# A change to a kernel

A Trainium2 kernel in Tile. Each change is traced through the code before it is run; then its result is given, and at the end why.

## The inputs

The reference program's inputs, by name, type and shape:

~~~text
x: float32 [625, 1024]
src: int32 [20625]
dst: int32 [20625]
edge_type_8: int32 [20625]
L0_gnn_weight: float32 [8, 1024, 1024]
L0_gnn_root: float32 [1024, 1024]
L0_gnn_bias: float32 [1024]
L0_gnn_w_gate: float32 [2048, 1024]
L0_gnn_b_gate: float32 [1024]
L0_ffn_weight_int8: int8 [1024, 1024]
L0_ffn_weight_scale: float32 [1024, 1]
L0_ffn_bias: float32 [1024]
L1_gnn_W: float32 [1024, 1024]
L1_gnn_b: float32 [1024]
L1_ffn_router_w: float32 [1024, 8]
L1_ffn_w1: float32 [8, 1024, 256]
L1_ffn_b1: float32 [8, 256]
L1_ffn_w2: float32 [8, 256, 1024]
L1_ffn_b2: float32 [8, 1024]
L1_ffn_sw1: float32 [1024, 256]
L1_ffn_sb1: float32 [256]
L1_ffn_sw2: float32 [256, 1024]
L1_ffn_sb2: float32 [1024]
~~~

## The kernel

This version passes the check below. Parts that the changes do not touch are left out, as marked.

~~~python
from contextlib import ExitStack
import concourse.bass as bass
import concourse.tile as tile
from concourse import mybir
from concourse.masks import make_identity
from concourse._compat import with_exitstack
F32 = mybir.dt.float32
BF16 = mybir.dt.bfloat16
F32R = mybir.dt.float32r
I32 = mybir.dt.int32
I8 = mybir.dt.int8
AF = mybir.ActivationFunctionType
ALU = mybir.AluOpType
AX = mybir.AxisListType
PSUM = bass.MemoryType.PSUM
DRAM = bass.MemoryType.DRAM
N = 625
D = 1024
P = 125
P16 = 112
NT = N // P
KD = D // 128
HC = 512
R = 8
E = 20625
ET = E // P
LIMIT = 4095
PAIRS = ((0, 1), (2, 3))
EG = 11
BEFORE = 4096.0
YB = 8
NE = 8
NL = 3
F = 256
CAP = 196
CP = CAP // 2
EPS = 1e-5
MAGIC = 12582912.0
NN = N * N
ZC = 509
COLS = 48 * ZC
# ... lines 42 to 73 left out
):
    nc = tc.nc
    const = ctx.enter_context(tc.tile_pool(name="const", bufs=1))
    keep = ctx.enter_context(tc.tile_pool(name="keep", bufs=1))
    small = ctx.enter_context(tc.tile_pool(name="small", bufs=4))
    dram = ctx.enter_context(tc.tile_pool(name="dram", bufs=1, space=DRAM))
    ps_mm = ctx.enter_context(tc.tile_pool(name="ps_mm", bufs=4, space=PSUM))
    ps_tr = ctx.enter_context(tc.tile_pool(name="ps_tr", bufs=2, space=PSUM))
    ps_sm = ctx.enter_context(tc.tile_pool(name="ps_sm", bufs=2, space=PSUM))
    wts = ctx.enter_context(tc.tile_pool(name="wts", bufs=4))
    def after(d, earlier):
        for e in earlier:
            tc.add_manual_dep(
                d.ins,
                e.ins.name,
                mybir.DependencyInfo(mybir.DependencyClass.Sync, mybir.DependencyReason.DATA),
                reason="memory that indices choose",
            )
    def behind(d, earlier):
        tc.add_manual_dep(
            d.ins,
            earlier.ins.name,
            mybir.DependencyInfo(mybir.DependencyClass.NoSync, mybir.DependencyReason.DATA),
            reason="issue order",
        )
    def mm_tile():
        return ps_mm.tile([128, HC], F32, tag="mm", name="mm")
    queued = []
    def in_order(d):
        if queued:
            behind(d, queued[-1])
        queued.append(d)
        return d
    def spread(queue, o, i):
        return [queue.dma_start(o[a:b], i[a:b]) for a, b in ((0, P16), (P16, P))]
    def row_tile(pool, v, tag, queue=nc.sync):
        t = pool.tile([P, v.shape[0]], F32, tag=tag, name=tag)
        spread(queue, t, bass.AP(tensor=v.tensor, offset=v.offset, ap=[[0, P], [1, v.shape[0]]]))
        return t
    def w_chunk(pool, w, k0, c0, nk=4, cols=HC, chain=False):
        t = pool.tile([128, nk, cols], F32, tag="w", name="w")
        d = nc.sync.dma_start(
            t,
            w[k0 * 128 : (k0 + nk) * 128, c0 : c0 + cols].rearrange("(k p) n -> p k n", p=128),
        )
        if pool is wts or chain:
            in_order(d)
        return t
    def rsqrt(y, v, shape):
        s = small.tile(shape, F32, tag="rq_s", name="rq_s")
        nc.scalar.activation(s, v, AF.Sqrt)
        y0 = small.tile(shape, F32, tag="rq_y", name="rq_y")
        nc.vector.reciprocal(y0, s)
        t = small.tile(shape, F32, tag="rq_t", name="rq_t")
        nc.vector.tensor_mul(t, v, y0)
        nc.vector.tensor_mul(t, t, y0)
        nc.vector.tensor_scalar(t, t, -0.5, 1.5, op0=ALU.mult, op1=ALU.add)
        nc.vector.tensor_mul(y, y0, t)
    def ln_stats(mean_rstd, v):
        st = small.tile([P, 2, 6], F32, tag="ln_st", name="ln_st")
        for c in range(2):
            nc.vector.bn_stats(st[:, c, :], v[:, c * HC : (c + 1) * HC])
        mv = small.tile([P, 2], F32, tag="ln_mv", name="ln_mv")
        nc.vector.bn_aggr(mv, st.rearrange("p a b -> p (a b)"))
        nc.vector.tensor_copy(mean_rstd[:, 0:1], mv[:, 0:1])
        ve = small.tile([P, 1], F32, tag="ln_ve", name="ln_ve")
        nc.vector.tensor_scalar_add(ve, mv[:, 1:2], EPS)
        rsqrt(mean_rstd[:, 1:2], ve, [P, 1])
    def ln_apply(o, v, mean_rstd):
        return nc.vector.tensor_scalar(
            o, v, mean_rstd[:, 0:1], mean_rstd[:, 1:2], op0=ALU.subtract, op1=ALU.mult
        )
    def layernorm(o, v):
        mr = small.tile([P, 2], F32, tag="ln_mr", name="ln_mr")
        ln_stats(mr, v)
        return ln_apply(o, v, mr)
    def transposed(oT, c0, v, n, evacuate=None):
        for g in range(KD // 4):
            ps = ps_tr.tile([128, 4, 128], F32, tag="tr", name="tr")
            for k in range(4):
                f = (4 * g + k) * 128
                last = nc.tensor.transpose(ps[:, k, :n], v[:, f : f + 128], ident[:n, :n])
            o = oT[:, 4 * g : 4 * g + 4, c0 : c0 + n]
            if evacuate is None:
                nc.scalar.copy(o, ps[:, :, :n])
            else:
                evacuate(o, ps[:, :, :n])
        return last
    ident = const.tile([128, 128], F32, name="ident")
    make_identity(nc, ident)
    ones = const.tile([P, P], F32, name="ones")
    nc.vector.memset(ones, 1.0)
    ones_r = const.tile([P, 2], F32R, name="ones_r")
    nc.vector.tensor_copy(ones_r, ones[:, :2])
    tri = const.tile([P, P], F32, name="tri")
    nc.gpsimd.affine_select(
        tri, ones, pattern=[[1, P]], compare_op=ALU.is_gt, fill=0.0, base=0, channel_multiplier=-1
    )
    xT = keep.tile([128, KD, N], F32, name="xT")
    X = [keep.tile([P, D], F32, name=f"X{t}") for t in range(NT)]
    mr0 = [keep.tile([P, 2], F32, name=f"mr{t}") for t in range(NT)]
    rc = keep.tile([P, R, NT], F32, name="rc")
    deg = keep.tile([P, NT], F32, name="deg")
    btot_flat = keep.tile([128, NT * N], F32, name="btot")
    btot = btot_flat[:P, :].rearrange("p (k n) -> p k n", k=NT)
    tokens = dram.tile([N + 2 * CP, D], F32, name="tokens")
    total = dram.tile([N + 2 * CP, D], F32, name="total")
    key_rows = dram.tile([ET, P], F32, name="key_rows")
    convs = ctx.enter_context(ExitStack())
    yp = convs.enter_context(tc.tile_pool(name="yp", bufs=YB))
    units = ctx.enter_context(ExitStack())
    tp = units.enter_context(tc.tile_pool(name="tp", bufs=1))
    rows = units.enter_context(tc.tile_pool(name="rows", bufs=1))
    up = units.enter_context(tc.tile_pool(name="up", bufs=2))
    edges = ctx.enter_context(ExitStack())
    ep = edges.enter_context(tc.tile_pool(name="ep", bufs=1))
    ew = edges.enter_context(tc.tile_pool(name="ew", bufs=2))
    pe_last = None
    posted = []
    group = []
    counting = iter(())
    def on_pe(f, *args, **flags):
        nonlocal pe_last
        if pe_last is None:
            pe_last = f(*args, **flags)
        else:
            with tc.issue_after(pe_last.ins):
                pe_last = f(*args, **flags)
    def load_x(t):
        for d in spread(nc.sync, X[t], x[t * P : (t + 1) * P, :]):
            in_order(d)
    def weight_block(w, i, h):
        return w_chunk(wts, w, 4 * i, h * HC)
    load_x(NT - 1)
    root_w = [[weight_block(root, 0, 0), None], [None, None]]
    load_x(0)
    root_w[1][0] = weight_block(root, 1, 0)
    load_x(1)
    for i in range(2):
        root_w[i][1] = weight_block(root, i, 1)
    for t in range(2, NT - 1):
        load_x(t)
    if not exact:
        raw = ep.tile([P, 3, ET], I32, name="raw")
        for i, v in enumerate((src, dst, etype)):
            spread(nc.scalar, raw[:, i, :], v.rearrange("(p t) -> p t", p=P))
        zero = ep.tile([128, ZC], F32, name="zero")
        nc.vector.memset(zero, 0.0)
        table_rows = table.rearrange("(p c z) o -> p c (z o)", p=128, z=ZC)
        group = []
        def clear_table(c):
            group.append(
                in_order(
                    nc.sync.dma_start(
                        table_rows[:, c : c + 12, :], zero[:, None, :].to_broadcast([128, 12, ZC])
                    )
                )
            )
        clear_table(0)
        clear_table(12)
        fl = ep.tile([P, 3, ET], F32, name="fl")
        key = ep.tile([P, ET], F32, name="key")
        keyT = ep.tile([128, 2, P], F32, name="keyT")
        def make_keys():
            nc.vector.tensor_copy(fl, raw)
            nc.vector.scalar_tensor_tensor(
                key, fl[:, 0, :], float(N), fl[:, 1, :], op0=ALU.mult, op1=ALU.add
            )
            nc.vector.scalar_tensor_tensor(
                key, fl[:, 2, :], float(NN), key, op0=ALU.mult, op1=ALU.add
            )
            ps = ps_tr.tile([128, 4, 128], F32, tag="tr", name="tr")
            for i, n in enumerate((128, ET - 128)):
                nc.tensor.transpose(ps[:n, i, :P], key[:, i * 128 : i * 128 + n], ident[:P, :P])
                nc.vector.tensor_copy(keyT[:n, i, :], ps[:n, i, :P])
                for a, b in ((0, n // 16 * 16), (n // 16 * 16, n)):
                    if a < b:
                        nc.scalar.dma_start(key_rows[i * 128 + a : i * 128 + b, :], keyT[a:b, i, :])
        spare = ep.tile([P, EG], F32, name="spare")
        nc.gpsimd.iota(
            spare,
            pattern=[[P, EG]],
# ... lines 256 to 260 left out
        WM = (2 * EG - 1) * P
        wm = ep.tile([P, WM], F32, name="wm")
        nc.gpsimd.memset(wm, 1.0)
        nc.gpsimd.affine_select(
            wm,
            wm,
# ... lines 267 to 272 left out
        hits = ep.tile([P, ET], F32, name="hits")
        idx = ep.tile([P, ET], I32, name="idx")
        def count_edges():
            nonlocal group
            group_ = group
            last_sent = []
            for g in range(ET // EG):
                kr = ew.tile([P, EG * P], F32, tag="kr", name="kr")
                rows_g = key_rows[g * EG : (g + 1) * EG, :]
                d = nc.gpsimd.dma_start(
                    kr, bass.AP(tensor=rows_g.tensor, offset=rows_g.offset, ap=[[0, P], [1, EG * P]])
                )
                if g >= 3:
                    behind(d, last_sent[g - 3])
                for j in range(EG):
                    c = g * EG + j
                    junk = ep.tile([P, EG * P], F32, tag="junk", name="junk")
                    d = nc.vector.scalar_tensor_tensor(
                        junk,
                        kr,
                        key[:, c : c + 1],
                        wm[:, (EG - 1 - j) * P : (2 * EG - 1 - j) * P],
                        op0=ALU.is_equal,
                        op1=ALU.mult,
                        accum_out=hits[:, c : c + 1],
                    )
                    if posted:
                        behind(d, posted[-1])
                    yield
                s = slice(g * EG, (g + 1) * EG)
                first = ew.tile([P, EG], F32, tag="first", name="first")
                nc.vector.tensor_scalar(first, hits[:, s], BEFORE - 0.5, None, op0=ALU.is_lt)
                dd = ew.tile([P, EG], F32, tag="dd", name="dd")
                nc.vector.tensor_sub(dd, key[:, s], spare)
                nc.vector.tensor_mul(dd, dd, first)
                nc.vector.tensor_add(idx[:, s], dd, spare)
                sent = []
                for j in range(EG):
                    c = g * EG + j
                    d = nc.gpsimd.indirect_dma_start(
                        out=table,
                        out_offset=bass.IndirectOffsetOnAxis(ap=idx[:, c : c + 1], axis=0),
                        in_=hits[:, c : c + 1],
                        in_offset=None,
                        compute_op=ALU.add,
                    )
                    for other in sent:
                        tc.declare_no_dep(d.ins, other.ins, reason="keys of a group differ")
                    after(d, group_)
                    sent.append(d)
                group_ = sent
                last_sent.append(sent[-1])
            group = group_
    rel_b_row = row_tile(rows, rel_b, "row", nc.scalar)
    b_gate_row = row_tile(rows, b_gate, "row2", nc.scalar)
    sums = btot_flat[:, : 3 * len(PAIRS) * 4 * P].rearrange("p (s k n) -> p s k n", k=4, n=P)
    def block(t, i):
        return xT[:, 4 * i : 4 * i + 4, t * P : (t + 1) * P]
    def post(d):
        posted.append(d)
    def combine_rows(p):
        t0, t1 = PAIRS[p]
        s1, s2, s4 = (sums[:, 3 * p + i] for i in range(3))
        nc.vector.tensor_add(s1, block(t1, 0), block(t1, 1))
        nc.vector.tensor_sub(s2, s1, block(t0, 0))
        nc.vector.tensor_sub(block(t1, 0), block(t0, 0), block(t1, 0))
        post(nc.vector.tensor_sub(s4, block(t0, 1), s2))
    def combine_weights(b):
        t1, t2, t4 = (tp.tile([128, 4, HC], F32, tag=f"t{i}", name=f"t{i}") for i in (1, 2, 4))
        for o, v, w in ((t1, b[0][1], b[0][0]), (t2, b[1][1], t1), (t4, b[1][0], t2)):
            d = nc.vector.tensor_sub(o, v, w)
            if posted:
                behind(d, posted[-1])
        return t1, t2, t4
    def quarter(ps, lhs, rhs, start=True, stop=True):
        for k in range(4):
            last = nc.tensor.matmul(
                ps[:P, :], lhs[:, k], rhs[:, k], start=(start and k == 0), stop=(stop and k == 3)
            )
        return last
    paced = 0
    def go_on():
        nonlocal paced
        paced += 1
        for _ in range(2 if paced % 6 == 0 else 1):
            next(counting, None)
    def tile_alone(b, put, h):
        ps = mm_tile()
        for i in range(2):
            on_pe(quarter, ps, block(NT - 1, i), b[i][h], i == 0, i == 1)
            go_on()
        nc.scalar.copy(put(NT - 1, h), ps[:P, :])
    def tile_pair(b, ts, put, p, between=()):
        t0, t1 = PAIRS[p]
        s1, s2, s4 = (sums[:, 3 * p + i] for i in range(3))
        steps = iter(between)
        def product(lhs, rhs):
            ps = mm_tile()
            on_pe(quarter, ps, lhs, rhs)
            for f in next(steps, ()):
                f()
            go_on()
            return ps[:P, :]
        p1, u2, u3 = (up.tile([P, HC], F32, tag=f"u{i}", name=f"u{i}") for i in range(3))
        ps = product(block(t0, 0), b[0][0])
        nc.scalar.copy(p1, ps)
        ps = product(s2, ts[1])
        post(nc.vector.tensor_add(u2, ps, p1))
        ps = product(block(t0, 1), b[1][0])
        post(nc.vector.tensor_add(put(t0, 0), ps, p1))
        ps = product(block(t1, 0), b[0][1])
        post(nc.vector.tensor_add(u3, ps, u2))
        ps = product(s1, ts[0])
        post(nc.vector.tensor_add(put(t1, 1), ps, u3))
        post(nc.vector.tensor_add(u2, ps, u2))
        ps = product(block(t1, 1), ts[2])
        post(nc.vector.tensor_add(put(t1, 0), ps, u3))
        ps = product(s4, b[1][1])
        post(nc.vector.tensor_add(put(t0, 1), ps, u2))
    def last_weight(b):
        nc.vector.tensor_sub(b[0][1], b[1][1], b[0][1])
    def normed_tile(t):
        ln_stats(mr0[t], X[t])
        ln_apply(X[t], X[t], mr0[t])
    def turned_tile(t):
        on_pe(transposed, xT, t * P, X[t], P)
    def put_root(t, h):
        return X[t][:, h * HC : (h + 1) * HC]
    normed_tile(NT - 1)
    turned_tile(NT - 1)
    normed_tile(0)
    if not exact:
        make_keys()
    normed_tile(1)
    tile_alone(root_w, put_root, 0)
    turned_tile(0)
    turned_tile(1)
    combine_rows(0)
    root_t = combine_weights(root_w)
    tile_alone(root_w, put_root, 1)
    last_weight(root_w)
    for t in range(2, NT - 1):
        normed_tile(t)
    tile_pair(
        root_w, root_t, put_root, 0,
        [(), (), (), (), (lambda: turned_tile(2),), (lambda: turned_tile(3), lambda: combine_rows(1))],
    )
    tile_pair(root_w, root_t, put_root, 1)
    for t in range(NT):
        nc.vector.tensor_add(X[t], X[t], rel_b_row)
    ydram = [dram.tile([P, NT, D], F32, name=f"yd{r}") for r in range(R)]
    held = {}
    GATE_X = R
    def unit(r):
        nonlocal counting
        w = rel_w[r] if r < R else w_gate[D:]
        b = [[None, None], [None, None]]
        for h in range(2):
            for i in range(2):
                b[i][h] = weight_block(w, i, h)
                if r == 0 and not exact and i == 1:
                    clear_table(24 + 12 * h)
        if r == 0 and not exact:
            counting = count_edges()
        ys = {}
        def put(t, h):
            if t not in ys:
                ys[t] = yp.tile([P, D], F32, tag="y", name="y")
            return ys[t][:, h * HC : (h + 1) * HC]
        def send(ts):
            for t in ts:
                if r == GATE_X:
                    nc.vector.tensor_add(ys[t], ys[t], b_gate_row)
                if r < R - 1:
                    spread(nc.scalar, ydram[r][:, t, :], ys[t])
                elif r == GATE_X:
                    spread(nc.scalar, gate_x[:, t, :], ys[t])
        ts = combine_weights(b)
        for h in range(2):
            tile_alone(b, put, h)
        last_weight(b)
        send((NT - 1,))
        for p in range(len(PAIRS)):
            tile_pair(b, ts, put, p)
            send(PAIRS[p])
        held[r] = ys
    gate_x = dram.tile([P, NT, D], F32, name="gate_x")
    for r in (*range(R - 1), GATE_X, R - 1):
        unit(r)
    for _ in counting:
        pass
    act_last = nc.scalar.copy(rc[:, 0, :], ident[:P, :NT])
    edges.close()
    units.close()
    counts = table[: R * NN, :].rearrange("(r s d) o -> r s (d o)", r=R, s=N)
    bp = convs.enter_context(tc.tile_pool(name="bp", bufs=2))
    crp = convs.enter_context(tc.tile_pool(name="crp", bufs=1))
    hp = convs.enter_context(tc.tile_pool(name="hp", bufs=7))
    def apply_counts(r, h, a, y, pool):
        hs = slice(h * HC, (h + 1) * HC)
        if h == 0:
            one = (ones_r if a.dtype == F32R else ones)[:, :2]
            crow = pool.tile([1, N], F32, tag="crow", name="crow")
            for c0, c1 in ((0, 376), (375, N)):
                cn = ps_sm.tile([128, HC], F32, tag="sm", name="cn")
                for k in range(NT):
                    nc.tensor.matmul(
                        cn[:2, : c1 - c0], one, a[:, k, c0:c1], start=(k == 0), stop=(k == NT - 1)
                    )
                nc.vector.tensor_scalar_max(crow[:, c0:c1], cn[:1, : c1 - c0], 1.0)
        for t in range(NT):
            ps = mm_tile()
            for k in range(NT):
                lhs = a[:, k, t * P : (t + 1) * P]
                for part in y[k]:
                    last = nc.tensor.matmul(
                        ps[:P, :],
                        lhs,
                        part,
                        start=(k == 0 and part is y[k][0]),
                        stop=(k == NT - 1 and part is y[k][-1]),
                    )
            if h == 0 and t == 0:
                ct = ps_tr.tile([128, 4, 128], F32, tag="tr", name="tr")
                for j in range(NT):
                    nc.tensor.matmul(
                        ct[:P, 0, j : j + 1], crow[:, j * P : (j + 1) * P], ones[:1, :1]
                    )
                nc.vector.reciprocal(rc[:, r, :], ct[:P, 0, :NT])
            added = nc.vector.scalar_tensor_tensor(
                X[t][:, hs],
                ps[:P, :],
                rc[:, r, t : t + 1],
                X[t][:, hs],
                op0=ALU.mult,
                op1=ALU.add,
            )
        return last, added
    counted = {}
    def count_tiles(r):
        return counts[r].rearrange("(k p) d -> p k d", p=P)
    for r in range(R):
        for a, b in ((0, P16), (P16, P)):
            d = nc.gpsimd.dma_start(
                btot[a:b], count_tiles(r)[a:b], **({"accum_op": ALU.add} if r else {})
            )
            after(d, group)
    def load_counts(r):
        counted[r] = bp.tile([P, NT, N], F32 if exact else F32R, tag="b", name="b")
        for d in spread(nc.sync, counted[r].bitcast(F32), count_tiles(r)):
            after(in_order(d), group)
    def load_y(r, ks):
        for k in ks:
            y = yp.tile([P, D], F32, tag="y", name="y")
            for d in spread(nc.sync, y, ydram[r][:, k, :]):
                in_order(d)
            held.setdefault(r, {})[k] = y
    def use_counts(r):
        for h in range(2):
            halves = []
            for k in range(NT):
                y = held[r][k][:, h * HC : (h + 1) * HC]
                if exact:
                    halves.append([y])
                    continue
                hi = hp.tile([P, HC], F32R, tag="hi", name="hi")
                behind(nc.scalar.copy(hi, y), act_last)
                lo = hp.tile([P, HC], F32R, tag="lo", name="lo")
                nc.vector.tensor_sub(lo, y, hi.bitcast(F32))
                halves.append([lo, hi])
            with tc.issue_after(pe_last.ins):
                last, added = apply_counts(r, h, counted[r], halves, crp)
        return last, added
    order = [R - 1, *range(R - 1)]
    load_counts(order[0])
    load_counts(order[1])
    gate_w = [[weight_block(w_gate, i, h) for i in range(2)] for h in range(2)]
    for n, r in enumerate(order):
        if n + 1 < R:
            load_y(order[n + 1], range(YB - NT))
        pe_last, added = use_counts(r)
        if n + 1 < R:
            load_y(order[n + 1], range(YB - NT, NT))
        if n + 2 < R:
            load_counts(order[n + 2])
    convs.close()
    late = ctx.enter_context(tc.tile_pool(name="late", bufs=4))
    work = ctx.enter_context(tc.tile_pool(name="work", bufs=2))
    mp = ctx.enter_context(tc.tile_pool(name="mp", bufs=1))
    tail = ctx.enter_context(ExitStack())
    cp = tail.enter_context(tc.tile_pool(name="cp", bufs=1))
    gated = tail.enter_context(ExitStack())
    gp = gated.enter_context(tc.tile_pool(name="gp", bufs=1))
    def flat_tile(dt=F32):
        return gp.tile([128, NT * D], dt, tag="flat", name="flat")
    flat = flat_tile()
    uT = flat[:, : KD * N].rearrange("p (k n) -> p k n", k=KD)
    th, gx = [], []
    for t in range(NT):
        transposed(uT, t * P, X[t], P)
        th_flat = gp.tile([128, D], F32, name=f"th{t}")
        th.append(th_flat[:P, :])
        nc.scalar.activation(th[t], X[t], AF.Tanh)
        for d in spread(nc.sync, X[t], x[t * P : (t + 1) * P, :]):
            in_order(d)
    for t in range(NT):
        xn = work.tile([P, D], F32, tag="xn", name="xn")
        ln_apply(xn, X[t], mr0[t])
        nc.vector.tensor_sub(th[t], th[t], xn)
        nc.gpsimd.tensor_add(X[t], X[t], xn)
    def gate(t, h):
        hs = slice(h * HC, (h + 1) * HC)
        ps = mm_tile()
        for i in range(2):
            for k in range(4):
                last = nc.tensor.matmul(
                    ps[:P, :],
                    uT[:, 4 * i + k, t * P : (t + 1) * P],
                    gate_w[h][i][:, k, :],
                    start=(i == 0 and k == 0),
                    stop=(i == 1 and k == 3),
                )
        z = work.tile([P, HC], F32, tag="z", name="z")
        nc.vector.tensor_add(z, ps[:P, :], gx[t][:, hs])
        nc.vector.tensor_mul(z, z, th[t][:, hs])
        added = nc.vector.tensor_add(X[t][:, hs], z, X[t][:, hs])
        return last, added
    def raw_chunk():
        return late.tile([128, 4, HC], F32, tag="w", name="w").rearrange("p a b -> p (a b)")
# ... lines 602 to 609 left out
    for k in range(KD):
        nc.gpsimd.tensor_copy(wb[k // 4][:, k % 4, :], w8[:, k, :])
    q_bias_row = row_tile(work, q_bias, "row")
    am = gp.tile([P, NT], F32, name="am")
    dis = cp.tile([P, NT], F32, name="dis")
    for t in range(NT):
        gx_t = work.tile([P, D], F32, tag="gx", name="gx")
        for d in spread(nc.sync, gx_t, gate_x[:, t, :]):
            in_order(d)
        gx.append(gx_t)
        for h in range(2):
            with tc.issue_after(pe_last.ins):
                pe_last, added = gate(t, h)
        if t == 1:
            behind(nc.vector.tensor_reduce(deg, btot, AX.X, ALU.add), added)
            dm = small.tile([P, 1], F32, tag="dm", name="dm")
            nc.vector.tensor_reduce(dm, deg, AX.X, ALU.max)
            deg1 = cp.tile([P, NT], F32, name="deg1")
            nc.vector.tensor_scalar_add(deg1, deg, 1.0)
            rsqrt(dis, deg1, [P, NT])
            for k in range(NT):
                nc.vector.tensor_add(
                    btot[:, k, k * P : (k + 1) * P], btot[:, k, k * P : (k + 1) * P], ident[:P, :P]
                )
        if t == 3 and not exact:
            ps = ps_sm.tile([128, HC], F32, tag="sm", name="dmT")
            with tc.issue_after(pe_last.ins):
                pe_last = nc.tensor.transpose(ps[:P, :P], dm.to_broadcast([P, P]), ident[:P, :P])
            nc.vector.tensor_reduce(dmi, ps[:P, :P], AX.X, ALU.max)
        xq = th[t]
        layernorm(xq, X[t])
        nc.vector.tensor_reduce(am[:, t : t + 1], xq, AX.X, ALU.max, apply_absolute_value=True)
        if t < NT - 1:
            transposed(xT, t * P, xq, P)
            nc.gpsimd.tensor_add(X[t], X[t], q_bias_row)
    aT = cp.tile([P, NT * N], F32 if exact else F32R, tag="aT", name="aT")
    aT = aT.rearrange("p (k n) -> p k n", k=NT)
    with tc.issue_after(pe_last.ins):
        for k in range(NT):
            for j0, j1 in ((0, 4), (4, NT)):
                ps = ps_tr.tile([128, 4, 128], F32, tag="tr", name="tr")
                for j in range(j0, j1):
                    nc.tensor.transpose(
                        ps[:P, j - j0, :P], btot[:, k, j * P : (j + 1) * P], ident[:P, :P]
                    )
                nc.scalar.copy(aT[:, j0:j1, k * P : (k + 1) * P], ps[:P, : j1 - j0, :P])
        transposed(xT, (NT - 1) * P, th[NT - 1], P)
    am1 = small.tile([P, 1], F32, tag="am1", name="am1")
    nc.vector.tensor_reduce(am1, am, AX.X, ALU.max)
    ps = ps_sm.tile([128, HC], F32, tag="sm", name="amT")
    pe_last = nc.tensor.transpose(ps[:, :P], am1.to_broadcast([P, 128]), ident[:P, :P])
    xs_scale = small.tile([128, 1], F32, tag="xs_scale", name="xs_scale")
    nc.vector.tensor_reduce(xs_scale, ps[:, :P], AX.X, ALU.max)
    nc.vector.tensor_scalar(xs_scale, xs_scale, 1.0 / 127.0, EPS, op0=ALU.mult, op1=ALU.max)
    inv = small.tile([128, 1], F32, tag="inv", name="inv")
    nc.vector.reciprocal(inv, xs_scale)
    q_flat = btot_flat.bitcast(BF16)[:, : KD * N]
    qT = q_flat.rearrange("p (k n) -> p k n", k=KD)
    dve_last = []
    def in_turn(d):
        if dve_last:
            behind(d, dve_last[-1])
        dve_last.append(d)
    def quantize(t):
        v = xT[:, :, t * P : (t + 1) * P]
        in_turn(nc.vector.tensor_scalar(v, v, inv, MAGIC, op0=ALU.mult, op1=ALU.add))
        q = qT[:, :, t * P : (t + 1) * P]
        nc.vector.tensor_scalar(q, v, MAGIC - 128.0, MAGIC, op0=ALU.max, op1=ALU.subtract)
        in_turn(nc.vector.tensor_scalar_min(q, q, 127.0))
        if t == NT - 1:
            in_turn(nc.vector.tensor_add(X[t], X[t], q_bias_row))
    q_scale_row = row_tile(work, q_scale, "row")
    gcn_b_row = row_tile(work, gcn_b, "row")
# ... lines 683 to 685 left out
    if not exact:
        los = [late.tile([128, 2 * D], F32R, tag="w", name="w") for _ in range((NT + 1) // 2)]
        for t in range(NT):
            parts[t].append(los[t // 2][:P, t % 2 * D : (t % 2 + 1) * D])
    def quantized(t):
        for h in range(2):
# ... lines 692 to 701 left out
            z = work.tile([P, HC], F32, tag="z", name="z")
# ... lines 703 to 710 left out
    def columns(t):
        transposed(xT, t * P, th[t], P)
        for h in range(2):
# ... lines 714 to 723 left out
            z = work.tile([P, HC], F32, tag="z", name="z")
# ... lines 725 to 739 left out
    def rows_of(t, h, ps, ks):
        for k in ks:
            for part in parts[k]:
                last = nc.tensor.matmul(
                    ps[:P, :],
                    aT[:, k, t * P : (t + 1) * P],
                    part[:, h * HC : (h + 1) * HC],
                    start=(k == 0 and part is parts[k][0]),
                    stop=(k == NT - 1 and part is parts[k][-1]),
                )
        return last
    rw = mp.tile([128, KD, NE], F32, name="rw")
    nc.scalar.dma_start(rw, router_w.rearrange("(k p) e -> p k e", p=128))
    b1_sb = mp.tile([128, NE, 2], F32, name="b1_sb")
    nc.scalar.dma_start(b1_sb, b1)
    sb1_sb = mp.tile([128, 2], F32, name="sb1_sb")
    nc.scalar.dma_start(sb1_sb, sb1)
    zrow = work.tile([P, D], F32, tag="xn", name="xn")[:CP, :]
# ... lines 758 to 762 left out
    def iota(t, pattern, base, channel):
        nc.gpsimd.iota(
            t,
            pattern=pattern,
            base=base,
            channel_multiplier=channel,
            allow_small_or_imprecise_dtypes=True,
        )
        return t
    io8 = iota(mp.tile([P, NT, NE], F32, name="io8"), [[0, NT], [1, NE]], -NE, 0)
    io_cap = iota(mp.tile([P, CAP], F32, name="io_cap"), [[1, CAP]], 0, 0)
    io_tok = iota(mp.tile([P, NT, NE], F32, name="io_tok"), [[P, NT], [0, NE]], 0, 1)
    io_free = iota(mp.tile([CP, 2, NE], F32, name="io_free"), [[CP, 2], [0, NE]], N, 1)
    digits = mp.tile([P, NT, 2], BF16, name="digits")
    iota(digits[:, :, 0], [[1, NT]], 0, 0)
    iota(digits[:, :, 1], [[0, NT]], 0, 1)
    ones_b = mp.tile([P, P], BF16, name="ones_b")
    nc.gpsimd.tensor_copy(ones_b, ones)
    tri_b = mp.tile([P, P], BF16, name="tri_b")
    nc.gpsimd.tensor_copy(tri_b, tri)
    lgT = mp.tile([NE, N], F32, name="lgT")
    ps_lg = ps_sm.tile([128, HC], F32, tag="sm", name="lg")
# ... lines 785 to 806 left out
    def router(t):
        transposed(xT, t * P, th[t], P)
        ts = slice(t * P, (t + 1) * P)
        ps = ps_sm.tile([128, HC], F32, tag="sm", name="lgT")
        for k in range(KD):
            last = nc.tensor.matmul(
                ps[:NE, :P], rw[:, k, :], xT[:, k, ts], start=(k == 0), stop=(k == KD - 1)
            )
        nc.scalar.copy(lgT[:, ts], ps[:NE, :P])
        return last
    hidden = []
    def shared_hidden(fc):
        f, c0, c1 = fc
# ... lines 820 to 834 left out
    def logits(_):
        for t in range(NT):
            last = nc.tensor.transpose(
                ps_lg[:P, t * NE : (t + 1) * NE], lgT[:, t * P : (t + 1) * P], ident[:NE, :NE]
            )
        return last
    def in_steps(steps):
        nonlocal pe_last
        for step, arg in steps:
            with tc.issue_after(pe_last.ins):
                pe_last = step(arg)
# ... lines 846 to 853 left out
    def tile3(name, dt=F32):
        return mp.tile(S3, dt, name=name)
    def tile2(name):
        return mp.tile([P, NT], F32, name=name)
    def wide(v):
        return v[:, :, None].to_broadcast(S3)
# ... lines 860 to 870 left out
    NM = 2 * NE + NL
    both = mp.tile([P, NT, NM], BF16, name="masks")
# ... lines 873 to 875 left out
    def argmax_mask(i, v):
        top = tile2(f"top{i}")
        nc.vector.tensor_reduce(top, v, AX.X, ALU.max)
        eq = tile3(f"eq{i}")
        nc.vector.tensor_tensor(eq, v, wide(top), ALU.is_equal)
        nc.vector.tensor_mul(eq, eq, io8)
        nc.vector.tensor_reduce(best[i], eq, AX.X, ALU.min)
        nc.vector.tensor_tensor(masks[:, :, i, :], io8, wide(best[i]), ALU.is_equal)
# ... lines 884 to 890 left out
    pos_tile = ps_sm.tile([128, HC], F32, tag="sm", name="pos")
    pos_ps = pos_tile[:P, : (NT + 1) * NM].rearrange("p (t c) -> p t c", t=NT + 1)
    def positions(_):
        for t in range(NT + 1):
            for j in range(t):
                last = nc.tensor.matmul(
                    pos_ps[:, t, :], ones_b, both[:, j, :], start=(j == 0), stop=(t == NT and j == t - 1)
                )
            if t < NT:
                nc.tensor.matmul(pos_ps[:, t, :], tri_b, both[:, t, :], start=(t == 0), stop=True)
        return last
    in_steps(((positions, None), (shared_hidden, (0, 3 * P, N)), (shared_hidden, (1, 3 * P, N))))
    pos_all = mp.tile([P, NT + 1, NM], F32, name="posn")
    nc.vector.tensor_copy(pos_all, pos_ps)
    pos = pos_all[:, :, : 2 * NE].rearrange("p t (i e) -> p t i e", i=2)
    taken = mp.tile([P, 1, NE], F32, name="taken")
# ... lines 907 to 910 left out
    brings = mp.tile([P, 2, NT, NE, 3], F32, name="brings")
# ... lines 912 to 935 left out
    slots = mp.tile([CP, 2, NE, 3], F32, name="slots")
    token_i = mp.tile([CP, 2, NE], I32, name="token_i")
    free = mp.tile([CP, 2, NE], F32, name="free")
    numbered = []
    def fill_slots(j):
        ps = ps_sm.tile([128, HC], F32, tag="sm", name="slots")
# ... lines 942 to 955 left out
    aT_flat = cp.tile([P, NT * N], F32, tag="aT", name="aT")
    spots = aT_flat[:, : NL * NT * CAP // 2].bitcast(BF16)
    spots = spots.rearrange("p (e t c) -> p e t c", e=NL, t=NT)
    before = mp.tile([P, NT, NL], F32, name="before")
    out_i = mp.tile([CP, 2, NL], I32, name="out_i")
    def find_others():
        nc.vector.tensor_scalar(before, others, -float(N), float(N), op0=ALU.mult, op1=ALU.add)
        nc.vector.tensor_add(before, before, pos_all[:, :NT, 2 * NE :])
        for e in range(NL):
            for t in range(NT):
                d = nc.vector.tensor_scalar(
                    spots[:, e, t, :], io_cap, before[:, t, e : e + 1], None, op0=ALU.is_equal
                )
                behind(d, numbered[-1])
    def fill_others(_):
        ps = ps_sm.tile([128, HC], F32, tag="sm", name="others")
# ... lines 972 to 982 left out
        rest_of = mp.tile([CP, 2, NL], F32, name="rest_of")
        taken_of = slots[:, :, NE - NL :, 0]
        nc.vector.tensor_scalar(rest_of, ps[:, :, :, 0], float(P), None, op0=ALU.mult)
        nc.vector.tensor_add(rest_of, rest_of, ps[:, :, :, 1])
        nc.vector.tensor_scalar(out_i, taken_of, -1.0, 1.0, op0=ALU.mult, op1=ALU.add)
        nc.vector.tensor_mul(rest_of, rest_of, out_i)
        nc.vector.tensor_add(out_i, rest_of, slots[:, :, NE - NL :, 1])
        return last
    sb2_row = row_tile(work, sb2, "row")
    base = []
    def shared_out(t):
        for h in range(2):
            hs = slice(h * HC, (h + 1) * HC)
            ps = mm_tile()
            for f in range(2):
                last = nc.tensor.matmul(
                    ps[:P, :],
                    hT[:, f, t * P : (t + 1) * P],
# ... lines 1001 to 1004 left out
            z = work.tile([P, HC], F32, tag="z", name="z")
            nc.vector.tensor_add(z, ps[:P, :], sb2_row[:, hs])
            nc.vector.scalar_tensor_tensor(
                X[t][:, hs], z, 0.1, X[t][:, hs], op0=ALU.mult, op1=ALU.add
            )
        base.extend(spread(nc.sync, total[t * P : (t + 1) * P, :], X[t]))
# ... lines 1011 to 1014 left out
    tiles = {
        "xeT": [flat[:, c : c + KD * CAP].rearrange("p (k c) -> p k c", k=KD) for c in (2 * N, 2 * N + KD * CAP)],
        "ye": [v[:CP, : 2 * D].rearrange("p (j d) -> p j d", j=2) for v in (aT_flat, btot_flat)],
        "b2": [v[:CP, 2 * D : 3 * D] for v in (aT_flat, btot_flat)],
        "he": [th_flat[:, c : c + 2 * CAP].rearrange("p (f c) -> p f c", f=2) for c in (0, HC)],
    }
    def rows_at(j, e, direct=False):
        at = out_i[:, j, e - NE + NL :][:, :1] if direct else token_i[:, j, e : e + 1]
        return bass.IndirectOffsetOnAxis(ap=at, axis=0)
    def flat_rows(v):
        return v[:N, :].rearrange("n d -> (n d)").rearrange("(a b) -> a b", a=80)
    weights = {}
    def load_weights(e):
        weights[e] = (
            w_chunk(wts, w1[e], 0, 0, nk=KD, cols=F),
            w_chunk(late, w2[e], 0, 0, nk=2, cols=D, chain=True),
        )
    def load_bias(e):
        in_order(
            nc.sync.dma_start(
                tiles["b2"][e % 2],
                bass.AP(tensor=b2.tensor, offset=b2.offset + e * D, ap=[[0, CP], [1, D]]),
            )
        )
    def gather(e):
        for j in range(2):
            nc.gpsimd.indirect_dma_start(
                out=rows_of_slots(e, j), out_offset=None, in_=tokens, in_offset=rows_at(j, e)
            )
    def rows_of_slots(e, j):
        return th[2 * (e % 2) + j][:CP, :]
    def turn(e):
        for j in range(2):
            last = transposed(tiles["xeT"][e % 2], j * CP, rows_of_slots(e, j), CP)
        return last
# ... lines 1050 to 1061 left out
                tiles["he"][e % 2][:, f, :], ps[:, :CAP], AF.Silu, bias=b1_sb[:, e, f : f + 1]
# ... lines 1063 to 1066 left out
    def expert_out(e):
        nonlocal sent
        ye, b2_row, he = (tiles[v][e % 2] for v in ("ye", "b2", "he"))
        earlier, sent = sent, []
        for j in range(2):
            gate_of = slots[:, j, e, 2:3]
            b2g = work.tile([P, D], F32, tag="xn", name="xn")[:CP, :]
# ... lines 1074 to 1125 left out
def gnn_ffn_kernel(ctx: ExitStack, tc: tile.TileContext, *args: bass.AP):
    nc = tc.nc
    shared = ctx.enter_context(tc.tile_pool(name="shared", bufs=1))
    dram = ctx.enter_context(tc.tile_pool(name="shared_dram", bufs=1, space=DRAM))
    table = dram.tile([128 * COLS, 1], F32, name="table")
    dmi = shared.tile([P, 1], I32, name="dmi")
    sent = layers(tc, False, table, dmi, *args)
    most = nc.values_load(dmi[0:1, 0:1], min_val=0, max_val=E)
    with tc.If(most > LIMIT):
        layers(tc, True, table, dmi, *args, sent=sent)
_INS = [
# ... lines 1137 to 1141 left out
_LAYOUT = {
# ... lines 1143 to 1148 left out
_OUTS = [((N, D), "float32")]
def kernel(**inputs):
# ... lines 1151 to 1157 left out
    for name in _INS:
# ... lines 1159 to 1161 left out
        args.append(nc.dram_tensor(f"in_{name}_dram", a.shape, _mybir.dt.from_np(a.dtype), kind="ExternalInput").ap())
    for i, (shape, dtype) in enumerate(_OUTS):
        dt = _mybir.dt.from_np(_np.dtype(dtype))
        args.append(nc.dram_tensor(f"out_{i}_dram", shape, dt, kind="ExternalOutput").ap())
# ... lines 1166 to 1171 left out
~~~

## The check

Each version is built for the chip and then run in the instruction-level simulator with its race detector on. The run must end, and the outputs must be finite and agree with the reference within bounds. A version can fail by a data race, a semaphore race, a deadlock, NaN or inf, wrong values, a read of memory that it has not written, or a refusal by the build. The simulator fills memory that was never written with NaN and refuses most reads of bytes that still belong to an earlier tile. Tile gives a tile its slot at its first write; tiles of one tag take their slots in the order in which the code first writes them, while other ready work may be reordered; a deadlock over slots is found when the kernel is built. The race detector takes semaphore waits and drains, with what follows from them, as order. Queue order serves between TensorE's matmuls and transposes, except in the row-tile case below; on another engine it does not order a compute instruction's write after an earlier compute instruction's read, whatever the distance. It also counts as data races, when nothing orders them, two engines on one PSUM bank and 32-partition quadrant, reads included; two matmuls from different row tiles of one tiling mode into one bank and quadrant; and two Pool instructions in which different Q7 cores both read or both write the same 16 partitions, the cores being counted from each operand's start partition. A wait on an engine's compute instruction covers its earlier compute instructions. Most reads of SBUF or PSUM bytes last written under another tensor's name are refused, padding included.

## Change 1, to the kernel above

~~~diff
--- before.py
+++ after.py
@@ -131,14 +131,14 @@
         nc.vector.tensor_mul(y, y0, t)
     def ln_stats(mean_rstd, v):
         st = small.tile([P, 2, 6], F32, tag="ln_st", name="ln_st")
-        for c in range(2):
-            nc.vector.bn_stats(st[:, c, :], v[:, c * HC : (c + 1) * HC])
+        first, _ = [nc.vector.bn_stats(st[:, c, :], v[:, c * HC : (c + 1) * HC]) for c in range(2)]
         mv = small.tile([P, 2], F32, tag="ln_mv", name="ln_mv")
         nc.vector.bn_aggr(mv, st.rearrange("p a b -> p (a b)"))
         nc.vector.tensor_copy(mean_rstd[:, 0:1], mv[:, 0:1])
         ve = small.tile([P, 1], F32, tag="ln_ve", name="ln_ve")
         nc.vector.tensor_scalar_add(ve, mv[:, 1:2], EPS)
         rsqrt(mean_rstd[:, 1:2], ve, [P, 1])
+        return first
     def ln_apply(o, v, mean_rstd):
         return nc.vector.tensor_scalar(
             o, v, mean_rstd[:, 0:1], mean_rstd[:, 1:2], op0=ALU.subtract, op1=ALU.mult
@@ -173,6 +173,7 @@
     X = [keep.tile([P, D], F32, name=f"X{t}") for t in range(NT)]
     mr0 = [keep.tile([P, 2], F32, name=f"mr{t}") for t in range(NT)]
     rc = keep.tile([P, R, NT], F32, name="rc")
+    reached = keep.tile([P, R, NT], F32, name="reached")
     deg = keep.tile([P, NT], F32, name="deg")
     btot_flat = keep.tile([128, NT * N], F32, name="btot")
     btot = btot_flat[:P, :].rearrange("p (k n) -> p k n", k=NT)
@@ -235,7 +236,7 @@
         key = ep.tile([P, ET], F32, name="key")
         keyT = ep.tile([128, 2, P], F32, name="keyT")
         def make_keys():
-            nc.vector.tensor_copy(fl, raw)
+            behind(nc.vector.tensor_copy(fl, raw), normed[-1])
             nc.vector.scalar_tensor_tensor(
                 key, fl[:, 0, :], float(N), fl[:, 1, :], op0=ALU.mult, op1=ALU.add
             )
@@ -323,8 +324,6 @@
                 group_ = sent
                 last_sent.append(sent[-1])
             group = group_
-    rel_b_row = row_tile(rows, rel_b, "row", nc.scalar)
-    b_gate_row = row_tile(rows, b_gate, "row2", nc.scalar)
     sums = btot_flat[:, : 3 * len(PAIRS) * 4 * P].rearrange("p (s k n) -> p s k n", k=4, n=P)
     def block(t, i):
         return xT[:, 4 * i : 4 * i + 4, t * P : (t + 1) * P]
@@ -354,7 +353,7 @@
     def go_on():
         nonlocal paced
         paced += 1
-        for _ in range(2 if paced % 6 == 0 else 1):
+        for _ in range(2 if paced % 4 == 0 else 1):
             next(counting, None)
     def tile_alone(b, put, h):
         ps = mm_tile()
@@ -391,18 +390,21 @@
         post(nc.vector.tensor_add(put(t0, 1), ps, u2))
     def last_weight(b):
         nc.vector.tensor_sub(b[0][1], b[1][1], b[0][1])
+    normed = []
     def normed_tile(t):
-        ln_stats(mr0[t], X[t])
-        ln_apply(X[t], X[t], mr0[t])
+        d = ln_stats(mr0[t], X[t])
+        if normed:
+            behind(d, normed[-1])
+        normed.append(ln_apply(X[t], X[t], mr0[t]))
     def turned_tile(t):
         on_pe(transposed, xT, t * P, X[t], P)
     def put_root(t, h):
         return X[t][:, h * HC : (h + 1) * HC]
     normed_tile(NT - 1)
     turned_tile(NT - 1)
-    normed_tile(0)
     if not exact:
         make_keys()
+    normed_tile(0)
     normed_tile(1)
     tile_alone(root_w, put_root, 0)
     turned_tile(0)
@@ -410,6 +412,9 @@
     combine_rows(0)
     root_t = combine_weights(root_w)
     tile_alone(root_w, put_root, 1)
+    with tc.issue_after(pe_last.ins):
+        rel_b_row = row_tile(rows, rel_b, "row", nc.scalar)
+        b_gate_row = row_tile(rows, b_gate, "row2", nc.scalar)
     last_weight(root_w)
     for t in range(2, NT - 1):
         normed_tile(t)
@@ -417,6 +422,8 @@
         root_w, root_t, put_root, 0,
         [(), (), (), (), (lambda: turned_tile(2),), (lambda: turned_tile(3), lambda: combine_rows(1))],
     )
+    if not exact:
+        counting = count_edges()
     tile_pair(root_w, root_t, put_root, 1)
     for t in range(NT):
         nc.vector.tensor_add(X[t], X[t], rel_b_row)
@@ -424,7 +431,6 @@
     held = {}
     GATE_X = R
     def unit(r):
-        nonlocal counting
         w = rel_w[r] if r < R else w_gate[D:]
         b = [[None, None], [None, None]]
         for h in range(2):
@@ -432,8 +438,6 @@
                 b[i][h] = weight_block(w, i, h)
                 if r == 0 and not exact and i == 1:
                     clear_table(24 + 12 * h)
-        if r == 0 and not exact:
-            counting = count_edges()
         ys = {}
         def put(t, h):
             if t not in ys:
@@ -466,20 +470,10 @@
     units.close()
     counts = table[: R * NN, :].rearrange("(r s d) o -> r s (d o)", r=R, s=N)
     bp = convs.enter_context(tc.tile_pool(name="bp", bufs=2))
-    crp = convs.enter_context(tc.tile_pool(name="crp", bufs=1))
+    crp = convs.enter_context(tc.tile_pool(name="crp", bufs=2))
     hp = convs.enter_context(tc.tile_pool(name="hp", bufs=7))
-    def apply_counts(r, h, a, y, pool):
+    def apply_counts(r, h, a, y, beside):
         hs = slice(h * HC, (h + 1) * HC)
-        if h == 0:
-            one = (ones_r if a.dtype == F32R else ones)[:, :2]
-            crow = pool.tile([1, N], F32, tag="crow", name="crow")
-            for c0, c1 in ((0, 376), (375, N)):
-                cn = ps_sm.tile([128, HC], F32, tag="sm", name="cn")
-                for k in range(NT):
-                    nc.tensor.matmul(
-                        cn[:2, : c1 - c0], one, a[:, k, c0:c1], start=(k == 0), stop=(k == NT - 1)
-                    )
-                nc.vector.tensor_scalar_max(crow[:, c0:c1], cn[:1, : c1 - c0], 1.0)
         for t in range(NT):
             ps = mm_tile()
             for k in range(NT):
@@ -493,12 +487,16 @@
                         stop=(k == NT - 1 and part is y[k][-1]),
                     )
             if h == 0 and t == 0:
-                ct = ps_tr.tile([128, 4, 128], F32, tag="tr", name="tr")
+                ct = ps_tr.tile([128, 4, 128], F32, tag="tr", name="tr")[:P, 0, : 2 * NT]
                 for j in range(NT):
                     nc.tensor.matmul(
-                        ct[:P, 0, j : j + 1], crow[:, j * P : (j + 1) * P], ones[:1, :1]
+                        ct[:, 2 * j : 2 * j + 2],
+                        over[r][:, j * P : (j + 1) * P],
+                        (ones if exact else ones_r)[:, :2],
                     )
-                nc.vector.reciprocal(rc[:, r, :], ct[:P, 0, :NT])
+                ct = ct.rearrange("p (t v) -> p t v", v=2)[:, :, 0]
+                nc.vector.tensor_scalar_max(reached[:, r, :], ct, 1.0)
+                nc.vector.reciprocal(rc[:, r, :], reached[:, r, :])
             added = nc.vector.scalar_tensor_tensor(
                 X[t][:, hs],
                 ps[:P, :],
@@ -507,27 +505,36 @@
                 op0=ALU.mult,
                 op1=ALU.add,
             )
+            if (h, t) in beside:
+                beside[h, t]()
         return last, added
     counted = {}
     def count_tiles(r):
         return counts[r].rearrange("(k p) d -> p k d", p=P)
-    for r in range(R):
-        for a, b in ((0, P16), (P16, P)):
-            d = nc.gpsimd.dma_start(
-                btot[a:b], count_tiles(r)[a:b], **({"accum_op": ALU.add} if r else {})
-            )
-            after(d, group)
     def load_counts(r):
         counted[r] = bp.tile([P, NT, N], F32 if exact else F32R, tag="b", name="b")
         for d in spread(nc.sync, counted[r].bitcast(F32), count_tiles(r)):
             after(in_order(d), group)
+    over = {}
+    def over_sources(r):
+        over[r] = crp.tile([P, N], F32 if exact else F32R, tag="over", name="over")
+        with nc.allow_low_precision(reason="exact as long as the branch at the end isn't taken"):
+            nc.vector.tensor_reduce(
+                over[r], counted[r].bitcast(F32).rearrange("p k n -> p n k"), AX.X, ALU.add
+            )
+    def over_relations(r):
+        v = counted[r].bitcast(F32)
+        if r == order[0]:
+            nc.gpsimd.tensor_copy(btot, v)
+        else:
+            nc.vector.tensor_add(btot, btot, v)
     def load_y(r, ks):
         for k in ks:
             y = yp.tile([P, D], F32, tag="y", name="y")
             for d in spread(nc.sync, y, ydram[r][:, k, :]):
                 in_order(d)
             held.setdefault(r, {})[k] = y
-    def use_counts(r):
+    def use_counts(r, beside):
         for h in range(2):
             halves = []
             for k in range(NT):
@@ -541,16 +548,21 @@
                 nc.vector.tensor_sub(lo, y, hi.bitcast(F32))
                 halves.append([lo, hi])
             with tc.issue_after(pe_last.ins):
-                last, added = apply_counts(r, h, counted[r], halves, crp)
+                last, added = apply_counts(r, h, counted[r], halves, beside)
         return last, added
     order = [R - 1, *range(R - 1)]
     load_counts(order[0])
     load_counts(order[1])
-    gate_w = [[weight_block(w_gate, i, h) for i in range(2)] for h in range(2)]
+    over_sources(order[0])
     for n, r in enumerate(order):
+        if n == R - 3:
+            gate_w = [[weight_block(w_gate, i, h) for i in range(2)] for h in range(2)]
+        beside = {(0, 2): lambda r=r: over_relations(r)}
+        if n + 1 < R:
+            beside[1, 1] = lambda r=order[n + 1]: over_sources(r)
         if n + 1 < R:
             load_y(order[n + 1], range(YB - NT))
-        pe_last, added = use_counts(r)
+        pe_last, added = use_counts(r, beside)
         if n + 1 < R:
             load_y(order[n + 1], range(YB - NT, NT))
         if n + 2 < R:
@@ -567,15 +579,18 @@
         return gp.tile([128, NT * D], dt, tag="flat", name="flat")
     flat = flat_tile()
     uT = flat[:, : KD * N].rearrange("p (k n) -> p k n", k=KD)
-    th, gx = [], []
-    for t in range(NT):
-        transposed(uT, t * P, X[t], P)
-        th_flat = gp.tile([128, D], F32, name=f"th{t}")
-        th.append(th_flat[:P, :])
-        nc.scalar.activation(th[t], X[t], AF.Tanh)
+    th_flats, th, gx = [], [], []
+    def turn_u(t):
+        th_flats.append(gp.tile([128, D], F32, name=f"th{t}"))
+        th.append(th_flats[t][:P, :])
+        copied = []
+        def evacuate(o, v):
+            copied.append(nc.scalar.copy(o, v))
+        on_pe(transposed, uT, t * P, X[t], P, evacuate=evacuate)
+        behind(nc.scalar.activation(th[t], X[t], AF.Tanh), copied[-1])
         for d in spread(nc.sync, X[t], x[t * P : (t + 1) * P, :]):
             in_order(d)
-    for t in range(NT):
+    def mixed(t):
         xn = work.tile([P, D], F32, tag="xn", name="xn")
         ln_apply(xn, X[t], mr0[t])
         nc.vector.tensor_sub(th[t], th[t], xn)
@@ -612,6 +627,10 @@
     q_bias_row = row_tile(work, q_bias, "row")
     am = gp.tile([P, NT], F32, name="am")
     dis = cp.tile([P, NT], F32, name="dis")
+    turn_u(0)
+    turn_u(1)
+    mixed(0)
+    mixed(1)
     for t in range(NT):
         gx_t = work.tile([P, D], F32, tag="gx", name="gx")
         for d in spread(nc.sync, gx_t, gate_x[:, t, :]):
@@ -620,10 +639,19 @@
         for h in range(2):
             with tc.issue_after(pe_last.ins):
                 pe_last, added = gate(t, h)
+            if h == 0 and t >= 2:
+                on_pe(transposed, xT, (t - 2) * P, th[t - 2], P)
+        if t + 2 < NT:
+            turn_u(t + 2)
+        if 0 < t < NT - 1:
+            mixed(t + 1)
         if t == 1:
             behind(nc.vector.tensor_reduce(deg, btot, AX.X, ALU.add), added)
             dm = small.tile([P, 1], F32, tag="dm", name="dm")
             nc.vector.tensor_reduce(dm, deg, AX.X, ALU.max)
+            dm2 = small.tile([P, 1], F32, tag="dm2", name="dm2")
+            nc.vector.tensor_reduce(dm2, reached.rearrange("p r t -> p (r t)"), AX.X, ALU.max)
+            nc.vector.tensor_max(dm, dm, dm2)
             deg1 = cp.tile([P, NT], F32, name="deg1")
             nc.vector.tensor_scalar_add(deg1, deg, 1.0)
             rsqrt(dis, deg1, [P, NT])
@@ -640,8 +668,8 @@
         layernorm(xq, X[t])
         nc.vector.tensor_reduce(am[:, t : t + 1], xq, AX.X, ALU.max, apply_absolute_value=True)
         if t < NT - 1:
-            transposed(xT, t * P, xq, P)
             nc.gpsimd.tensor_add(X[t], X[t], q_bias_row)
+    on_pe(transposed, xT, (NT - 2) * P, th[NT - 2], P)
     aT = cp.tile([P, NT * N], F32 if exact else F32R, tag="aT", name="aT")
     aT = aT.rearrange("p (k n) -> p k n", k=NT)
     with tc.issue_after(pe_last.ins):
@@ -1016,7 +1044,7 @@
         "xeT": [flat[:, c : c + KD * CAP].rearrange("p (k c) -> p k c", k=KD) for c in (2 * N, 2 * N + KD * CAP)],
         "ye": [v[:CP, : 2 * D].rearrange("p (j d) -> p j d", j=2) for v in (aT_flat, btot_flat)],
         "b2": [v[:CP, 2 * D : 3 * D] for v in (aT_flat, btot_flat)],
-        "he": [th_flat[:, c : c + 2 * CAP].rearrange("p (f c) -> p f c", f=2) for c in (0, HC)],
+        "he": [th_flats[-1][:, c : c + 2 * CAP].rearrange("p (f c) -> p f c", f=2) for c in (0, HC)],
     }
     def rows_at(j, e, direct=False):
         at = out_i[:, j, e - NE + NL :][:, :1] if direct else token_i[:, j, e : e + 1]
~~~

### Trace

1. Hunks in order.
 - `ln_stats` builds both `bn_stats` in a list and returns the first.
 - New `reached`, `[P, 8, 5]` F32, in `keep`.
 - `make_keys`: the `fl` copy goes behind `normed[-1]`, and the call moves before `normed_tile(0)`.
 - `rel_b_row` and `b_gate_row` load later, on the ACT queue.
 - Pacing changes from `% 6` to `% 4`. `counting = count_edges()` moves before root pair 1.
 - `crp` gets 2 buffers. `crow`/`cn` are replaced by `over`, `[P, N]`, and five matmuls into a `tr` tile.
 - The accumulating DMAs into `btot` become a Pool copy and DVE adds, with `beside` callbacks.
 - `gate_w` loads at n == 5.
 - `turn_u` and `mixed` are interleaved with the gates. The transposes into `xT` lag two tiles.
 - `dm2` joins `dm`; `he` uses `th_flats[-1]`.

2. Names and LayerNorm order. `first, _ = [...]` unpacks exactly two entries. The first trip is `normed_tile(4)`: `normed` is empty, no edge is added, and `ln_apply` is appended. `make_keys()` follows, so `normed[-1]` exists. Then `normed_tile(0)` is put behind the apply of tile 4. Every edge runs from a later DVE instruction to an earlier one, so no cycle forms. The `tr` slots are first written in the order tile 4, keys, tile 0, which is the code's order.

3. Moved rows. `rel_b_row` is first read by `nc.vector.tensor_add(X[t], X[t], rel_b_row)` after root pair 1, and `b_gate_row` in unit 8. Both DMAs are written before that. The surrounding `issue_after` names a PE instruction while the DMAs sit on ACT; at most an edge to earlier work results. Closed.

4. Early start of counting. Does the first scatter miss the clears? `group_ = group` now runs at the first `next`, when the list holds only `clear_table(0)` and `clear_table(12)`. Go-ons so far: root tile 4 gives 2 + 2, pair 0 gives 7, so `paced` is 11. Pair 1 takes `paced` 12..18, doubling at 12 and 16: 9 `next` calls. The scatter for g = 0 runs on the 12th call, after 11 yields. Unit 0 first calls `clear_table(24)` and `clear_table(36)`, which do `group.append`. `group` is still the same list object as `group_`, because `group = group_` runs only at the generator's end. At `paced` 19 comes call 10, at 20 calls 11 and 12, and `after(d, group_)` sees four clears. The aliasing closes it.

5. Could that start deadlock? The g = 0 scatter waits for clear 36, which sits in the sync chain behind unit 0's weights, which need the four `wts` slots of `root_w`. Those are released by root matmuls and `last_weight`, none of which needs a count. The `kr` reads wait on `key_rows`, which comes from `make_keys`. The middle trip g = 3 adds `behind(d, last_sent[0])`, earlier again. The total: 9 units × 18 go-ons plus a quarter exceeds 165 yields, and `for _ in counting` drains any rest. `group` is then the last eleven scatters.

6. Low-level legality of `over`. The reduce reads `counted[r].bitcast(F32)` as `p n k`, reduces the innermost 5, and writes `[125, 625]`. The F32R output stands under `allow_low_precision`. Each matmul has stationary `[125, 125]` F32R and moving `ones_r[:, :2]` F32R; in the exact pass both are F32. Output columns 2j:2j+2, ten in all, fit one bank. The five write disjoint columns and none accumulates; per the Trainium skill's PSUM page `first_mm` clears bits, not data, so columns 0..7 survive the last one. `ct[:, :, 0]` picks columns 0, 2, .., 8, all written. `tensor_scalar_max` has a single PSUM input and an F32 SBUF output.

7. Values. `counted[r][p, k, n]` is source kP + p, destination n. Summing k and then the partitions gives the in-count of n, the same quantity `cn` held; tile j lands on partitions, as `rc[:, r, j]` needs. Does F32R lose counts? A partial sum above 4095 implies `reached` above 4095 up to rounding, and `tensor_max(dm, dm, dm2)` feeds that into `most > LIMIT`. All eight `r` write `reached` before `dm2` reads it. Values hold.

8. Slots of `over` and `counted`. At n = 0: counts of 7 and 0 are loaded and `over[7]` is made. At (0, 2) `over_relations(7)` runs; at (1, 1) `over_sources(0)`. Counts of 1 then take the slot of counts 7, whose readers are all traced earlier. A middle trip, n = 3: order[4]'s counts were loaded at the end of n = 2, before `over_sources` reads them. At n = 7 no further source is made. `over` needs two slots live at most: the present one is read at (0, 0), the next written at (1, 1). `added` is still the last t's instruction.

9. `btot`. Its bytes held `sums`, under the same tile `btot_flat`. The Pool copy is SBUF to SBUF from partition 0 on both sides, legal for Pool. Its write after PE's reads of `sums` is a tracked hazard of one tile. Then DVE adds seven more relations; the copy comes first since `order[0]` is 7. Both DVE inputs start at partition 0, so the different-quadrant hang warned of in the Trainium skill's VectorE page does not arise. The removed DMAs' `after(d, group)` is no loss: `load_counts` keeps its own `after(in_order(d), group)`.

10. Gate pipeline by hand. Before the loop: `turn_u` 0 and 1, `mixed` 0 and 1.
 - t = 0: gate 0, `turn_u(2)`.
 - t = 1: gate 1, `turn_u(3)`, `mixed(2)`, degrees.
 - t = 2: gate 2 with the transpose of th[0] after h = 0, `turn_u(4)`, `mixed(3)`.
 - t = 3: transpose of th[1], `mixed(4)`.
 - t = 4: transpose of th[2].

 th[3] follows the loop and th[4] the `aT` block. Each `turn_u(t)` precedes `mixed(t)`, which precedes gate t; each th[t−2] is normalised before its transpose. `X[t]` is reloaded after its transpose and tanh, hazards on one tile. `copied[-1]` has two entries' worth by then, both on ACT, so `behind` is same-engine.

11. Queue and slots there. The sync order is X0, X1, gx0, X2, gx1, X3, gx2, X4, gx3, gx4. gx2 needs gx0 freed by gate 0, earlier. `xn` has two slots, used in order 0..4. The w loads in partly hidden lines 602–609 come earlier in the code than these, and the printed lines show no dependence of theirs on the reloads. `gate_w` at n == 5 needs unit weights freed long before, and is read after the loop.

12. Space. Growth outside `convs` is `reached` 160 B plus four `dm2` slots of 32 B. The counting phase adds to roughly 204,000 B: keep 53,500, wts 32,768, yp/tp/rows/up 77,824, ep/ew 36,400, the rest about 3,400. About 208 KiB is 212,992 B, leaving nearly 9 KB. In the convs phase `crp` adds about 2,500 B to a smaller total, near 180,000 B. It fits.

13. Weighing. No fault was met. The riskiest new access is the g = 0 scatter against the late clears, closed by `group.append` on the aliased list before the 12th `next`. Next comes the F32R reduce, covered by `allow_low_precision`. What remains open is builder acceptance of the two-column F32R matmul and hidden uses of `th_flat`. The forecast is a pass.

Verdict before the run: it passes the check (chance of passing: 85 in 100).

### Result

The version passed the check. It also gave the right result on a Trainium2 chip.

## Why change 1 passed

A near version deadlocked:

~~~text
DeadlockException: Deadlock detected!
Tile row_4751 (needed by I-4752, InstDMACopy from kernel.py::108) is waiting for a slot of tag 'row' (without tag= or offset=, a tile's tag is its name) of pool 'work' (bufs=2); all of that tag's slots are held by row_4294, row_4748.
If the tiles on a line above must be live at the same time, raise bufs= for their tag or give some of them another tag.
  line 1192, in kernel: with _tile.TileContext(nc) as tc:
~~~

From that version to this one:

~~~diff
--- before.py
+++ after.py
@@ -580,18 +580,16 @@
     flat = flat_tile()
     uT = flat[:, : KD * N].rearrange("p (k n) -> p k n", k=KD)
-    th, gx, tanhs = [], [], []
+    th_flats, th, gx = [], [], []
     def turn_u(t):
+        th_flats.append(gp.tile([128, D], F32, name=f"th{t}"))
+        th.append(th_flats[t][:P, :])
+        copied = []
         def evacuate(o, v):
-            d = nc.scalar.copy(o, v)
-            if t < 2:
-                behind(tanhs[t], d)
+            copied.append(nc.scalar.copy(o, v))
         on_pe(transposed, uT, t * P, X[t], P, evacuate=evacuate)
-    for t in range(NT):
-        th_flat = gp.tile([128, D], F32, name=f"th{t}")
-        th.append(th_flat[:P, :])
-        tanhs.append(nc.scalar.activation(th[t], X[t], AF.Tanh))
+        behind(nc.scalar.activation(th[t], X[t], AF.Tanh), copied[-1])
         for d in spread(nc.sync, X[t], x[t * P : (t + 1) * P, :]):
             in_order(d)
-    for t in range(NT):
+    def mixed(t):
         xn = work.tile([P, D], F32, tag="xn", name="xn")
         ln_apply(xn, X[t], mr0[t])
@@ -632,4 +630,6 @@
     turn_u(0)
     turn_u(1)
+    mixed(0)
+    mixed(1)
     for t in range(NT):
         gx_t = work.tile([P, D], F32, tag="gx", name="gx")
@@ -644,4 +644,6 @@
         if t + 2 < NT:
             turn_u(t + 2)
+        if 0 < t < NT - 1:
+            mixed(t + 1)
         if t == 1:
             behind(nc.vector.tensor_reduce(deg, btot, AX.X, ALU.add), added)
@@ -1043,5 +1045,5 @@
         "ye": [v[:CP, : 2 * D].rearrange("p (j d) -> p j d", j=2) for v in (aT_flat, btot_flat)],
         "b2": [v[:CP, 2 * D : 3 * D] for v in (aT_flat, btot_flat)],
-        "he": [th_flat[:, c : c + 2 * CAP].rearrange("p (f c) -> p f c", f=2) for c in (0, HC)],
+        "he": [th_flats[-1][:, c : c + 2 * CAP].rearrange("p (f c) -> p f c", f=2) for c in (0, HC)],
     }
     def rows_at(j, e, direct=False):
~~~

The place most easily broken is `turn_u`: PE must read `X[t]` before `x` is reloaded over it. `on_pe(transposed, uT, ...)` is traced first. `behind(nc.scalar.activation(th[t], X[t], AF.Tanh), copied[-1])` then orders tanh after that tile's last evacuation copy. Only afterwards does `spread` reload `X[t]`, and `mixed(t)` follows. Every edge points to earlier code.

In the near version all five tanhs, reloads and mixing steps were traced before `turn_u(0)`. Its transpose therefore depended on the mixed `X[0]`, hence on the reload, which had to wait for the tanh's read. `behind(tanhs[t], d)` made that tanh wait for the copy out of this transpose. The cycle is tanh, reload, mixing, transpose, copy, tanh, for tiles 0 and 1.

The message names a consequence: the third `row` tile gets no slot in `work`. Likely `q_bias_row` and `q_scale_row` hold the two slots and `gcn_b_row` waits. The adds that read `q_bias_row` lie downstream of the cycle. The hunks leave `bufs=2` alone, so slot count did not decide it.

The deciding rule comes from the code: an added edge must not run against the data dependences. Without the edge, the near version's transposes would have read mixed tiles, giving wrong values (not run).

The trace in hindsight. Step 10 decided it: "`X[t]` is reloaded after its transpose and tanh", with `turn_u(t)` before `mixed(t)`, is the order the near version broke. It noted the `copied[-1]` edge as same-engine without spelling out that it points backward.

The recount agrees: `paced` 11 after pair 0, 9 calls in pair 1, scatter on call 12, and 18 go-ons per unit.

Step 11 leaned on left-out lines for the `w` loads. The pass settles step 13's doubts: the two-column F32R matmul is accepted by the build, and no left-out line fails for want of `th_flat`. The separate chip run gave the right result.

To carry over. When in-place tile work is split into pipelined helpers with an added issue-order edge, follow the edge together with the tile's read, reload and later-read dependences, and check that the later instruction it holds back is not already needed by the one it waits for.
